# A change to a kernel

A Trainium2 kernel in raw Bass. Each change is traced through the code before it is run; then its result is given, and at the end why.

## The reference

~~~python
import numpy as np
import jax
import jax.numpy as jnp
def _softmax(x, axis=-1):
    return jax.nn.softmax(x, axis=axis)
def _gelu(x):
    return jax.nn.gelu(x, approximate=True)
def _silu(x):
    return jax.nn.silu(x)
def _sigmoid(x):
    return jax.nn.sigmoid(x)
def _layernorm(x, axis=-1, eps=1e-05):
    m = jnp.mean(x, axis=axis, keepdims=True)
    v = jnp.var(x, axis=axis, keepdims=True)
    return (x - m) / jnp.sqrt(v + eps)
def _scatter_add(tgt, idx, src, axis=0):
    return tgt.at[idx].add(src)
def _segment_sum(src, seg, n):
    return jax.ops.segment_sum(src, seg, n)
kernel_name = 'mk_adj_resnorm_d1_adj_r2_c253b2'
def setup_inputs(seed: int=0):
    np.random.seed(seed)
    _w = jnp.asarray
    def _rec_inputs():
        import jax
        import jax.numpy as jnp
        _gk = jax.random.key(seed)
        x = -0.0005207 + 1.001 * jax.random.normal(jax.random.fold_in(_gk, 1), (8192, 128), jnp.float32)
        _w = (1.0 + jnp.arange(8192, dtype=jnp.float32)) ** (-0.5)
        _w = _w / _w.mean()
        _pij = jnp.clip(0.00195312 * _w[:, None] * _w[None, :], 0.0, 1.0)
        _a = jax.random.uniform(jax.random.fold_in(_gk, 2), (8192, 8192)) < _pij
        adj = _a.astype(jnp.int32)
        return (x, adj)
    x, adj = _rec_inputs()
    def _L0_gnn_setup():
        import jax, jax.numpy as jnp
        import numpy as np
        ALPHA = 0.2
        MASK_VAL = -9000000000000000.0
        key = jax.random.key(seed)
        k1, k2, k3, k4 = jax.random.split(key, 4)
        N, Fin, Fout = (4096, 128, 128)
        h = jax.random.normal(k1, (N, Fin), dtype=jnp.float32)
        adj = jax.random.randint(k2, (N, N), 0, 2, dtype=jnp.int32)
        W = jax.random.normal(k3, (Fin, Fout), dtype=jnp.float32) * 0.06
        a = jax.random.normal(k4, (2 * Fout, 1), dtype=jnp.float32) * 0.06
        return {'h': h, 'adj': adj, 'W': W, 'a': a}
    _L0_gnn_all = _L0_gnn_setup()
    _L0_gnn_in = {k: v for k, v in _L0_gnn_all.items() if k in ('W', 'a')}
    del _L0_gnn_all
    return {'x': x, 'adj': adj, 'L0_gnn_W': _L0_gnn_in['W'], 'L0_gnn_a': _L0_gnn_in['a']}
def reference(x, adj, L0_gnn_W, L0_gnn_a):
    import jax
    import jax.numpy as jnp
    def _L0_gnn_ref(h, adj, W, a):
        import jax, jax.numpy as jnp
        import numpy as np
        ALPHA = 0.2
        MASK_VAL = -9000000000000000.0
        Fout = W.shape[1]
        Wh = h @ W
        a1, a2 = (a[:Fout, 0], a[Fout:, 0])
        e = (Wh @ a1)[:, None] + (Wh @ a2)[None, :]
        e = jnp.where(e > 0, e, ALPHA * e)
        e = jnp.where(adj > 0, e, MASK_VAL)
        attention = jax.nn.softmax(e, axis=1)
        h_prime = attention @ Wh
        return jax.nn.elu(h_prime)
    x = _layernorm(x + _L0_gnn_ref(x, adj, L0_gnn_W, L0_gnn_a), axis=-1)
    return x
_drawn_inputs = setup_inputs
def setup_inputs(seed=0):
    import zlib
    import numpy as np
    out = dict(_drawn_inputs(seed))
    spreads = {}
    factors = {}
    for name, (base, spread) in spreads.items():
        noise = np.random.default_rng([zlib.crc32(name.encode()), seed]).standard_normal(out[name].shape)
        drawn = base * np.exp(spread * noise) if base else spread * noise
        out[name] = jnp.asarray(drawn.astype(out[name].dtype))
    for name, factor in factors.items():
        out[name] = (out[name] * factor).astype(out[name].dtype)
    return out
~~~

## The kernel

This version passes the check below. Parts that the changes do not touch are left out, as marked.

~~~python
from contextlib import ExitStack
import concourse.bass as bass
from concourse import mybir
ALU = mybir.AluOpType
ACT = mybir.ActivationFunctionType
F32 = mybir.dt.float32
F16 = mybir.dt.float16
I32 = mybir.dt.int32
U8 = mybir.dt.uint8
F8 = mybir.dt.float8e4
AX = mybir.AxisListType
RMAX = bass.bass_isa.ReduceOp.max
P = 128
LEAK = 0.2
LN_EPS = 1e-5
TINY = 1e-30
V_TOP = 16384.0
MASKED = -9e15
NARROW = 8.0
def gat_kernel(nc, x, adj, W, a, out):
    N, D = x.shape
    assert D == P and N % 512 == 0
    RB = 4
    GROUP = RB * P
    NG = N // GROUP
    NC = N // P
    UC = 2
    SC = 4
    SLABS = NC // SC
    RING = 4
    MB = 6
    TB = 4
    DB = 4
    IB = 2
    PB = 4
    AHEAD = 2
    C1 = D + 1
    CW = D + 2
    XR = 4
    VQ = NC // SC
    SLAB = SC * GROUP
    with ExitStack() as ctx:
        def sb(name, shape, dt):
            return ctx.enter_context(nc.sbuf_tensor(name, shape, dt))
        def ps(name, shape, dt):
            return ctx.enter_context(nc.psum_tensor(name, shape, dt))
        def sem(name):
            return ctx.enter_context(nc.semaphore(name))
        slabs = sb("slabs", [P, RING * SLAB], I32)
        slab = [slabs[:, k * SLAB:(k + 1) * SLAB].rearrange("p (q h m) -> p q h m", q=2, h=2) for k in range(RING)]
        x_sign = sb("x_sign", [P, XR * GROUP], F32)
        x_bytes = x_sign[:, :].bitcast(U8)
        assert (IB + 2) * SLAB <= 4 * XR * GROUP
        mask_bytes = [sb(f"mask{k}", [P, SLAB], U8)[:, :] for k in range(MB - 2)]
        mask_bytes += [x_bytes[:, k * SLAB:(k + 1) * SLAB] for k in range(IB, IB + 2)]
        mask = [m.rearrange("p (q m h) -> p q h m", q=2, h=2) for m in mask_bytes]
        mask_rows = [m.bitcast(F16) for m in mask_bytes]
        mask_words = [m.rearrange("p (q m) -> p q m", q=2) for m in mask_rows]
        values = sb("values", [P, NC * 4 * C1], F16)
        V = values[:, :].rearrange("p (c k w) -> p c k w", k=4, w=C1)
        s_row = sb("s_row", [P, N], F32)
        neg_t = sb("neg_t", [P, NC], F32)
        alpha = sb("alpha", [P, NC], F32)
        beta = sb("beta", [P, NC], F32)
        ident = sb("ident", [P, P], F32)
        wh_max = sb("wh_max", [P, 1], F32)
        mean_wh = sb("mean_wh", [P, D], F32)
        shared = sb("shared", [P, NC * CW], F32)
        wh = shared[:, :].rearrange("p (c w) -> p c w", w=CW)
        W4 = SLAB // 4
        words = shared[:, :].bitcast(I32)
# ... lines 72 to 88 left out
        above = [x_sign[:, :].bitcast(U8)[:, k * SLAB:(k + 1) * SLAB] for k in range(IB)]
        above_words = [x_sign[:, :].bitcast(I32)[:, k * W4:(k + 1) * W4] for k in range(IB)]
# ... lines 91 to 97 left out
        T_MAX, WH_MAX, T_MIN_NEG, T_NEG, T_NEG_LEAK, WH_INV, TO_TOP, TO_MEAN, RANGE, NARROW_F = (
            slice(k, k + 1) for k in range(3, 13))
        gmax = sb("gmax", [P, NG], F32)
        ident_h = sb("ident_h", [P, P], F16)
        assert (2 * PB + DB) * W4 <= NC * CW
        swung_words = [words[:, (2 * PB + k) * W4:(2 * PB + k + 1) * W4] for k in range(DB)]
        scratch = sb("scratch", [P, 2 * RB * C1 + 6 * GROUP], F32)
        assert 2 * PB * W4 <= 2 * RB * C1 + 6 * GROUP
        first_words = scratch[:, :].bitcast(I32)
        def pos_words(g, k):
            return (words if g else first_words)[:, k * W4:(k + 1) * W4]
        def neg_words(g, k):
            return pos_words(g, PB + k)
        neg_part, mix = (scratch[:, k * RB * C1:(k + 1) * RB * C1].rearrange("p (r w) -> p r w", w=C1)
                         for k in range(2))
        wide = scratch[:, 2 * RB * C1:]
        x_res, fill, h, hneg, hpos, y_out = (
# ... lines 115 to 123 left out
        veps = sb("veps", [P, RB], F32)
        rstd = sb("rstd", [P, RB], F32)
        psT = [ps(f"psT{k}", [P, GROUP], F32) for k in range(TB)]
        turned = [psT[k][:, :].bitcast(F16).rearrange("p (c q m) -> p c q m", c=SC, q=2) for k in range(TB)]
        turned_words = [psT[k][:, :].bitcast(I32).rearrange("p (c q w) -> p c q w", c=SC, q=2) for k in range(TB)]
        swung = [m.bitcast(F16).rearrange("p (b w) -> p b w", w=P) for m in swung_words]
        def by_dma(n):
            return n >= SLABS and n % 2 == 1
        def pe_turns(n):
            return n + 1 if n < SLABS else SLABS + (n - SLABS) // 2 + 1
        def dma_turns(n):
            return (n - SLABS) // 2 % DB, (n - SLABS) // 2 // DB + 1
        def blocks_of(m):
            return m.rearrange("p (c q w) -> p c q w", c=SC, q=2)
        def turned_mask(n):
            if by_dma(n):
                return swung_words[dma_turns(n)[0]].rearrange("p (q c w) -> p c q w", c=SC, q=2)
            return turned_words[(pe_turns(n) - 1) % TB]
        def wait_turned(eng, n):
            if by_dma(n):
                slot, uses = dma_turns(n)
                eng.wait_ge(swung_landed[slot], 16 * uses)
            else:
                eng.wait_ge(psT_ready, pe_turns(n))
        acc = [ps(f"acc{r}", [P, 512], F32) for r in range(RB)]
        p_xt = [psT[2 * k][:, :] for k in range(2)]
        p_srow = [psT[2 * k + 1][:, :] for k in range(2)]
        p_mean = psT[3][:, 0:D]
# ... lines 152 to 156 left out
        swung_landed = [sem(f"swung_landed{k}") for k in range(DB)]
# ... lines 158 to 162 left out
        xt_ready = sem("xt_ready")
# ... lines 164 to 170 left out
        srow_copied = sem("srow_copied")
        gmax_ready = sem("gmax_ready")
        dve_step = sem("dve_step")
        pmax_in = sem("pmax_in")
        pmax_out = sem("pmax_out")
        bias_ready = sem("bias_ready")
        z_ready = sem("z_ready")
        q_ready = sem("q_ready")
        qs_ready = sem("qs_ready")
        high_act = sem("high_act")
        high_pool = sem("high_pool")
        low_parts = sem("low_parts")
        mask_ready = sem("mask_ready")
        psT_ready = sem("psT_ready")
        above_ready = sem("above_ready")
        pos_ready = sem("pos_ready")
        neg_ready = sem("neg_ready")
        slab_used = sem("slab_used")
# ... lines 189 to 216 left out
        def path_of(eng):
            eng.wait_ge(narrow_ready, 1)
            return eng.value_load(narrow[0:1, 0:1], min_val=0, max_val=1)
        def load_slab(eng, n):
            g, m, k = n // SLABS, n % SLABS, n % RING
            for q in range(2):
                eng.dma_start(slab[k][:, q, :, :], adj_pairs[:, 2 * g + q, :, m * SC * P:(m + 1) * SC * P]
                              ).then_inc(slab_landed[k], 16)
        block = ctx.enter_context(nc.Block())
        @block.sync
        def _(sp):
            def load_x(b, k, first):
                if not first:
                    sp.wait_ge(xt_ready, b * XR + k - XR + 1)
                sp.dma_start(x_nat[k], x_rows[:, bass.ds((b * XR + k) * RB, RB), :]).then_inc(x_landed[k], 16)
            for k in range(XR):
                load_x(0, k, True)
# ... lines 234 to 238 left out
            with sp.If(path_of(sp) == 1):
                sp.wait_ge(low_parts, VQ)
                sp.wait_ge(wt_ready, 3)
                for n in range(SLABS, NG * SLABS):
                    if by_dma(n):
                        slot, uses = dma_turns(n)
                        if uses > 1:
                            sp.wait_ge(neg_ready, n - 2 * DB + 1)
                        sp.wait_ge(mask_ready, n + 1)
                        sp.dma_start_transpose(swung[slot], mask_rows[n % MB]).then_inc(swung_landed[slot], 16)
            with sp.Else():
                for k in range(RING):
                    sp.wait_ge(slab_landed[k], 32)
                sp.wait_ge(mask_ready, AHEAD)
                sp.dma_start(adj_row, adj_rows[:, 0, :]).then_inc(row_landed, 16)
                with sp.Fori(1, NC) as i:
                    sp.wait_ge(scores_ready, i)
                    sp.dma_start(adj_row, adj_rows[:, bass.ds(i, 1), :]).then_inc(row_landed, 16)
            sp.wait_ge(out_stored, 16 * (NG + 1))
        @block.gpsimd
        def _(pool):
# ... lines 260 to 272 left out
            def high_values(m):
                cs = slice(m * SC, (m + 1) * SC)
                nc.gpsimd.tensor_tensor(V[:, cs, 2, :], wh[:, cs, 0:C1],
                                        q2[:, cs].unsqueeze(2).broadcast_to([P, SC, C1]), ALU.mult
                                        ).then_inc(high_pool, 1)
            for m in range(VQ):
                high_values(m)
            def rows(m):
                return m.unsqueeze(2).broadcast_to([P, RB, D])
            def number(k, shape):
                ap = numbers[:, k:k + 1]
                return ap.unsqueeze(2).broadcast_to(shape) if len(shape) == 3 else ap.broadcast_to(shape)
            tt = nc.gpsimd.tensor_tensor
            full, few = [P, RB, D], [P, RB]
            STEPS = 7
# ... lines 288 to 290 left out
                def chain(ins):
                    ins.then_inc(pool_step, 1)
                    n[0] += 1
                    pool.wait_ge(pool_step, base + n[0])
# ... lines 295 to 320 left out
        def _(act):
# ... lines 322 to 324 left out
            def turn_x(g, k):
                act.wait_ge(xt_ready, g + 1)
                if not (type(g) is int and g < 2):
                    act.wait_ge(wh_ready, g - 1)
                nc.scalar.copy(x_t[k][:, :], p_xt[k]).then_inc(xt_copied, 1)
            def keep_wh(g, k):
                act.wait_ge(wh_ready, g + 1)
                if not (type(g) is int and g < 2):
                    act.wait_ge(srow_ready, g - 1)
                half = p_wh[k][1].rearrange("p (c w) -> p c w", w=CW)
                nc.scalar.copy(s_cols[k][:, 2:4], half[:, :, D + 1]).then_inc(s_cols_act, 1)
                nc.scalar.copy(wh[:, bass.ds(g * RB + 2, 2), :], half).then_inc(wh_act, 1)
            def keep_s(g, k):
                act.wait_ge(srow_ready, g + 1)
                nc.scalar.copy(s_row[:, bass.ds(g * GROUP, GROUP)], p_srow[k]).then_inc(srow_copied, 1)
# ... lines 340 to 354 left out
            def normalize(n):
                act.wait_ge(slab_landed[n % RING], 32 * (n // RING + 1))
                if n >= MB:
                    wait_turned(act, n - MB)
                elif n >= MB - 2:
                    act.wait_ge(xt_ready, NG)
                nc.scalar.activation(mask[n % MB], slab[n % RING], ACT.Sign).then_inc(mask_ready, 1)
            def load_next(n):
                if n + RING < NG * SLABS:
                    act.wait_ge(mask_ready, n + 1)
                    load_slab(act, n + RING)
            for m in range(AHEAD):
                normalize(m)
            act.wait_ge(bias_ready, 2)
            nc.scalar.activation(q1[:, :], neg_t[:, :], ACT.Exp, bias=stat[:, T_NEG], scale=-1.0).then_inc(q_ready, 1)
            nc.scalar.activation(q2[:, :], neg_t[:, :], ACT.Exp, bias=stat[:, T_NEG_LEAK], scale=-LEAK).then_inc(q_ready, 1)
            def factors():
                act.wait_ge(z_ready, 2)
                nc.scalar.activation(alpha[:, :], zmin[:, :], ACT.Exp).then_inc(q_ready, 1)
                nc.scalar.activation(beta[:, :], zmax[:, :], ACT.Exp, scale=-1.0).then_inc(q_ready, 1)
            def high_values(m):
                if m == 0:
                    act.wait_ge(qs_ready, 2)
                for c in range(m * SC, (m + 1) * SC):
                    ins = nc.scalar.activation(V[:, c, 0, :], wh[:, c, 0:C1], ACT.Copy, scale=q1[:, c:c + 1])
                ins.then_inc(high_act, 1)
            def evacuate(g):
                if type(g) is not int or g > 0:
                    act.wait_ge(total_ready, g)
                for r in range(RB):
                    if r < RB - 1:
                        act.wait_ge(sums_done, (RB - 1) * g + r + 1)
                    else:
                        act.wait_ge(slab_used, SLABS * g + SLABS)
                    for part, k, factor in ((neg_part, 2, beta), (rest_part, 1, alpha)):
                        nc.scalar.activation(part[:, r, :], acc[r][:, k * C1:(k + 1) * C1], ACT.Copy,
                                             scale=factor[:, bass.ds(g * RB + r, 1)]).then_inc(part_ready, 1)
            def elu(g):
                act.wait_ge(h_ready, g + 1)
                nc.scalar.activation(hpos[:, :, :], h[:, :, :], ACT.Relu).then_inc(elu_parts, 1)
                nc.scalar.activation(hneg[:, :, :], h[:, :, :], ACT.Relu, scale=-1.0).then_inc(elu_parts, 1)
                act.wait_ge(elu_parts, 3 * g + 2)
                nc.scalar.activation(hneg[:, :, :], hneg[:, :, :], ACT.Exp, scale=-1.0).then_inc(elu_parts, 1)
            def store(g):
                act.wait_ge(y_ready, g + 1)
                act.dma_start(out_rows[:, bass.ds(g * RB, RB), :], y_out[:, :, :]).then_inc(out_stored, 16)
            def load_res(g):
                if type(g) is not int or g > 0:
                    act.wait_ge(res_ready, g)
                act.dma_start(x_res[:, :, :], x_rows[:, bass.ds(g * RB, RB), :]).then_inc(x_res_landed, 16)
            def group(g, first):
                for m in range(SLABS):
                    if first:
                        high_values(m)
                        if m == 0:
                            factors()
                    if m == 4 and not first:
                        evacuate(g - 1)
                        load_res(g - 1)
                    if m == 9 and not first:
                        elu(g - 1)
                    if m == 15 and not first:
                        store(g - 1)
                    n = g * SLABS + m + AHEAD
                    if n < NG * SLABS:
                        normalize(n)
                        load_next(n - 1)
            def general_rows(i):
                act.wait_ge(scores_ready, i + 1)
                nc.scalar.activation(score, score, ACT.Exp, bias=neg_max[:, 0:1]).then_inc(probs_ready, 1)
            def general_group(g):
                load_res(g)
                for r in range(RB):
                    general_rows(g * RB + r)
                elu(g)
                store(g)
            def last_group(g):
                for r in range(RB):
                    act.wait_ge(last_step, 2 * RB + r + 1)
                    nc.scalar.activation(hneg[:, r, :], hneg[:, r, :], ACT.Exp).then_inc(elu_parts, 1)
                for r in range(0, RB, 2):
                    act.wait_ge(y_ready, g + r + 2)
                    act.dma_start(out_rows[:, g * RB + r:g * RB + r + 2, :], y_out[:, r:r + 2, :]).then_inc(out_stored, 16)
# ... lines 438 to 453 left out
        def _(dve):
            chained = [0]
            def link(ins):
                ins.then_inc(dve_step, 1)
                chained[0] += 1
                dve.wait_ge(dve_step, chained[0])
# ... lines 460 to 464 left out
            def keep_wh(g, k):
                dve.wait_ge(wh_ready, g + 1)
                if not (type(g) is int and g < 2):
                    dve.wait_ge(srow_ready, g - 1)
                half = p_wh[k][0].rearrange("p (c w) -> p c w", w=CW)
                nc.vector.tensor_copy(s_cols[k][:, 0:2], half[:, :, D + 1]).then_inc(s_cols_dve, 1)
                nc.vector.tensor_copy(wh[:, bass.ds(g * RB, 2), :], half).then_inc(wh_dve, 1)
            def largest_wh(g):
                dve.wait_ge(wh_dve, g + 1)
                dve.wait_ge(wh_act, g + 1)
                nc.vector.tensor_reduce(gmax[:, bass.ds(g, 1)], wh[:, bass.ds(g * RB, RB), 0:D], AX.XY, ALU.max,
                                        apply_absolute_value=True).then_inc(gmax_ready, 1)
# ... lines 477 to 483 left out
            largest_wh(NG - 1)
            nc.vector.tensor_reduce(stat[:, 0:1], wh[:, :, D], AX.X, ALU.max).then_inc(pmax_in, 1)
            nc.vector.tensor_reduce(stat[:, 2:3], wh[:, :, D], AX.X, ALU.min, negate=True).then_inc(pmax_in, 1)
            dve.wait_ge(gmax_ready, NG)
            nc.vector.tensor_reduce(stat[:, 1:2], gmax[:, :], AX.X, ALU.max).then_inc(pmax_in, 1)
            link(nc.vector.tensor_scalar(neg_t[:, :], wh[:, :, D], -1.0, None, ALU.mult))
            dve.wait_ge(pmax_out, 1)
            nc.vector.tensor_scalar(stat[:, T_NEG], stat[:, T_MAX], -1.0, None, ALU.mult).then_inc(bias_ready, 1)
            nc.vector.tensor_scalar(stat[:, T_NEG_LEAK], stat[:, T_MAX], -LEAK, None, ALU.mult).then_inc(bias_ready, 1)
            link(nc.vector.tensor_scalar(wh_max[:, :], stat[:, WH_MAX], TINY, None, ALU.max))
            link(nc.vector.reciprocal(stat[:, WH_INV], wh_max[:, :]))
            link(nc.vector.tensor_scalar(stat[:, TO_TOP], stat[:, WH_INV], V_TOP, None, ALU.mult))
            link(nc.vector.tensor_scalar(wh[:, :, D], wh[:, :, D], 0.0, wh_max[:, 0:1], ALU.mult, ALU.add))
            dve.wait_ge(q_ready, 2)
            nc.vector.tensor_scalar(q1[:, :], q1[:, :], stat[:, TO_TOP], None, ALU.mult).then_inc(qs_ready, 1)
            nc.vector.tensor_scalar(q2[:, :], q2[:, :], stat[:, TO_TOP], None, ALU.mult).then_inc(qs_ready, 1)
            dve.wait_ge(qs_ready, 2)
            def low_values(m):
                dve.wait_ge(high_act, m + 1)
                dve.wait_ge(high_pool, m + 1)
                for c in range(m * SC, (m + 1) * SC):
                    for k, q in ((0, q1), (2, q2)):
                        ins = nc.vector.scalar_tensor_tensor(V[:, c, k + 1, :], wh[:, c, 0:C1], q[:, c:c + 1],
                                                             V[:, c, k, :], ALU.mult, ALU.subtract)
                ins.then_inc(low_parts, 1)
            def take_mean():
                dve.wait_ge(wt_ready, 3)
                nc.vector.tensor_scalar(mean_wh[:, :], p_mean, stat[:, TO_MEAN], None, ALU.mult).then_inc(mean_taken, 1)
            nc.vector.tensor_tensor(stat[:, RANGE], stat[:, T_MAX], stat[:, T_MIN_NEG], ALU.add).then_inc(dve_step, 1)
            nc.vector.tensor_scalar(z08[:, :], wh[:, :, D + 1], stat[:, T_MAX], 1.0 - LEAK, ALU.add,
                                    ALU.mult).then_inc(dve_step, 1)
            chained[0] += 2
            dve.wait_ge(dve_step, chained[0])
            nc.vector.tensor_scalar(stat[:, NARROW_F], stat[:, RANGE], NARROW, None, ALU.is_le).then_inc(dve_step, 1)
            nc.vector.tensor_scalar(zmin[:, :], z08[:, :], 0.0, None, ALU.min).then_inc(z_ready, 1)
            nc.vector.tensor_scalar(zmax[:, :], z08[:, :], 0.0, None, ALU.max).then_inc(z_ready, 1)
            nc.vector.tensor_scalar(stat[:, TO_MEAN], stat[:, WH_INV], 1.0 / N, None, ALU.mult).then_inc(dve_step, 1)
            chained[0] += 2
            dve.wait_ge(dve_step, chained[0])
            nc.vector.tensor_copy(narrow[:, :], stat[:, NARROW_F]).then_inc(narrow_ready, 1)
            dve.wait_ge(srow_copied, NG)
            dve.wait_ge(xt_ready, NG)
            def compare(g, n, c0, m):
                for c in range(SC):
                    ins = nc.vector.tensor_scalar(above[m % IB][:, c * GROUP:(c + 1) * GROUP],
                                                  s_row[:, g * GROUP:(g + 1) * GROUP],
                                                  neg_t[:, c0 + c:c0 + c + 1], None, ALU.is_gt)
                ins.then_inc(above_ready, 1)
            def split(g, n):
                dve.wait_ge(above_ready, n + 1)
                wait_turned(dve, n)
                if n >= PB:
                    dve.wait_ge(slab_used, n - PB + 1)
                nc.vector.tensor_tensor(blocks_of(pos_words(g, n % PB)), turned_mask(n), blocks_of(above_words[n % IB]),
                                        ALU.bitwise_and).then_inc(pos_ready, 1)
            def rest(g, n):
                dve.wait_ge(pos_ready, n + 1)
                nc.vector.tensor_tensor(blocks_of(neg_words(g, n % PB)), turned_mask(n), blocks_of(pos_words(g, n % PB)),
                                        ALU.bitwise_xor).then_inc(neg_ready, 1)
            def combine(g, blocks=range(RB)):
                for r in blocks:
                    dve.wait_ge(part_ready, 2 * (RB * g + r) + 2)
                    nc.vector.scalar_tensor_tensor(mix[:, r, :], acc[r][:, 0:C1], alpha[:, bass.ds(g * RB + r, 1)],
                                                   neg_part[:, r, :], ALU.mult, ALU.add).then_inc(mix_ready, 1)
            def total(g):
                dve.wait_ge(mix_ready, RB * g + RB)
                nc.vector.tensor_tensor(mix[:, :, :], mix[:, :, :], rest_part[:, :, :], ALU.add).then_inc(total_ready, 1)
                dve.wait_ge(total_ready, g + 1)
            def invert(g):
                dve.wait_ge(mix_ready, RB * g + RB)
                nc.vector.tensor_scalar(empty[:, :], mix[:, :, D], 0.0, None, ALU.is_equal).then_inc(inverse_ready, 1)
                nc.vector.scalar_tensor_tensor(den[:, :], mix[:, :, D], 0.0, mix[:, :, D], ALU.is_equal,
                                               ALU.add).then_inc(den_ready, 1)
                dve.wait_ge(den_ready, g + 1)
                nc.vector.reciprocal(rden[:, :], den[:, :]).then_inc(inverse_ready, 1)
            def statistics(g):
                dve.wait_ge(res_ready, g + 1)
                for r in range(RB):
                    nc.vector.bn_stats(bn[:, r, :], h[:, r, :]).then_inc(bn_done, 1)
            def aggregate():
                for r in range(RB):
                    ins = nc.vector.bn_aggr(mv[:, r, :], bn[:, r, :])
                ins.then_inc(mv_ready, 1)
            def group(g, first, last=False):
                for m in range(SLABS):
                    n = g * SLABS + m
                    if m == 2 and not first:
                        combine(g - 1)
                    if m == 11 and not first:
                        dve.wait_ge(bn_done, RB * g)
                    if first:
                        low_values(m)
                    split(g, n)
                    if m + 1 < SLABS:
                        compare(g, n + 1, (m + 1) * SC, m + 1)
                    elif not last:
                        compare(g + 1, n + 1, 0, 0)
                    rest(g, n)
                    if first and m == 0:
                        take_mean()
                    if not first:
                        if m == 2:
                            total(g - 1)
                        if m == 3:
                            invert(g - 1)
                        if m == 10:
                            statistics(g - 1)
                        if m == 11:
                            aggregate()
            def general_turns(i, first, out_of):
                with dve.Fori(0, NC // RB) as q:
                    dve.wait_ge(turn_ready, i * (NC // RB) + q + 1)
                    out_of(q).then_inc(turn_copied, 1)
            def general_rows(i):
                step = 3 * i
                dve.wait_ge(row_landed, 16 * (i + 1))
                nc.vector.tensor_scalar(cap, adj_row, 0.0, -0.5, ALU.is_gt, ALU.add)
                nc.vector.tensor_scalar(leaky[:, :], t_row, wh[:, bass.ds(i, 1), D + 1], None,
                                        ALU.add).then_inc(score_step, 1)
                dve.wait_ge(score_step, step + 1)
                nc.vector.scalar_tensor_tensor(leaky[:, :], leaky[:, :], LEAK, leaky[:, :], ALU.mult,
                                               ALU.max).then_inc(score_step, 1)
                dve.wait_ge(score_step, step + 2)
                nc.vector.scalar_tensor_tensor(score, cap, -2.0 * MASKED, leaky[:, :], ALU.mult,
                                               ALU.min).then_inc(score_step, 1)
                dve.wait_ge(score_step, step + 3)
                nc.vector.tensor_reduce(neg_max[:, :], score, AX.X, ALU.max, negate=True).then_inc(scores_ready, 1)
                general_turns(i + 1, False, lambda q: nc.vector.tensor_copy(x_t[0][:, :], p_xt[0]))
            def general_sums(g):
                for r in range(RB):
                    i = g * RB + r
                    general_rows(i)
                    dve.wait_ge(sums_ready, i + 1)
                    nc.vector.tensor_copy(mix[:, r, :], acc[0][:, 0:C1]).then_inc(mix_ready, 1)
            def general_group(g):
                general_sums(g)
                invert(g)
                statistics(g)
                dve.wait_ge(bn_done, RB * g + RB)
                nc.vector.tensor_copy(spare[:, :], neg_max[:, :])
                aggregate()
            def last_group(g):
# ... lines 626 to 640 left out
                for r in range(RB):
                    dve.wait_ge(elu_parts, 3 * g + r + 1)
                    nc.vector.scalar_tensor_tensor(hpos[:, r, :], hneg[:, r, :], -1.0, h[:, r, :],
                                                   ALU.add, ALU.max).then_inc(last_step, 1)
                dve.wait_ge(x_res_landed, 16 * (g + 1))
                for r in range(RB):
# ... lines 647 to 655 left out
                for r in range(RB):
                    nc.vector.tensor_scalar(y_out[:, r, :], h[:, r, :], mv[:, r, 0:1], rstd[:, r:r + 1],
                                            ALU.subtract, ALU.mult).then_inc(y_ready, 1)
            compare(0, 0, 0, 0)
            path = path_of(dve)
            with dve.If(path == 1):
                group(0, True)
# ... lines 663 to 666 left out
            with dve.Else():
                dve.wait_ge(high_pool, VQ)
                take_mean()
                nc.vector.memset(wh[:, :, D], 1.0).then_inc(ones_col, 1)
                nc.vector.memset(wh_max[:, :], 1.0).then_inc(ones_col, 1)
                general_turns(0, True, lambda q: nc.vector.tensor_scalar(
                    t_row[:, bass.ds(q * GROUP, GROUP)], p_xt[0], -1.0, None, ALU.mult))
                dve.wait_ge(turn_copied, NC // RB)
                general_group(0)
                with dve.Fori(1, NG - 1) as g:
# ... lines 677 to 680 left out
        def _(pe):
# ... lines 682 to 684 left out
            def turn_x(b, i):
                g, k = b * XR + i, i % 2
                pe.wait_ge(x_landed[i], 16 * (b + 1))
                if not (type(g) is int and g < 2):
                    pe.wait_ge(xt_copied, g - 1)
                for r in range(RB):
                    ins = nc.tensor.transpose(p_xt[k][:, r * P:(r + 1) * P], x_nat[i][:, r, :], ident[:, :])
                ins.then_inc(xt_ready, 1)
            def project_x(g, k):
                pe.wait_ge(xt_copied, g + 1)
                if not (type(g) is int and g < 2):
                    pe.wait_ge(wh_dve, g - 1)
                    pe.wait_ge(wh_act, g - 1)
                    pe.wait_ge(s_cols_dve, g - 1)
                    pe.wait_ge(s_cols_act, g - 1)
                for r in range(RB):
                    ins = mm(p_wh[k][r // 2][:, (r % 2) * CW:(r % 2 + 1) * CW], x_t[k][:, r * P:(r + 1) * P],
                             w_in[:, :], start=True, stop=True)
                ins.then_inc(wh_ready, 1)
            def turn_s(g, k):
                pe.wait_ge(s_cols_dve, g + 1)
                pe.wait_ge(s_cols_act, g + 1)
                if not (type(g) is int and g < 2):
                    pe.wait_ge(srow_copied, g - 1)
                for r in range(RB):
                    ins = nc.tensor.transpose(p_srow[k][:, r * P:(r + 1) * P],
                                              s_cols[k][:, r:r + 1].broadcast_to([P, P]), ident[:, :])
                ins.then_inc(srow_ready, 1)
# ... lines 713 to 732 left out
            pe.wait_ge(wh_act, NG)
            pe.wait_ge(srow_copied, NG)
            pe.wait_ge(xt_copied, NG)
            def sum_values(chunks):
                for c in chunks:
                    ins = mm(p_mean, ones[:, :], wh[:, c, 0:D], start=(c == 0), stop=(c == NC - 1))
                if chunks[-1] == NC - 1:
                    ins.then_inc(wt_ready, 1)
            def transposes(n, chunks=range(SC)):
                k = (pe_turns(n) - 1) % TB
                for c in chunks:
                    for q in range(2):
                        ins = nc.tensor.transpose(turned[k][:, c, q, :], mask_words[n % MB][:, q, c * P:(c + 1) * P],
                                                  ident_h[:, :])
                if chunks[-1] == SC - 1:
                    ins.then_inc(psT_ready, 1)
            def products(g, m, taken, turns=None):
                pos, neg = (pick(g, m % PB).bitcast(F8) for pick in (pos_words, neg_words))
                by_chunk = [(c, r) for c in range(UC) for r in range(RB)]
                by_block = [(c, r) for r in range(RB) for c in range(UC)]
                for half in range(0, SC, UC):
                    begins = m == 0 and half == 0
                    ends = m == SLABS - 1 and half == SC - UC
                    for c, r in by_block if begins or ends else by_chunk:
                        start, stop = begins and c == 0, ends and c == UC - 1
                        if start and taken is not None:
                            pe.wait_ge(mix_ready, taken + r)
                            transposes(turns, range(r * SC // RB, (r + 1) * SC // RB))
                        at = ((half + c) * RB + r) * P
                        values_of = V[:, m * SC + half + c, :, :]
                        mm(acc[r][:, 0:2 * C1], pos[:, at:at + P], values_of[:, 0:2, :],
                           start=start, stop=False, skip_group_check=True)
                        for k in (2, 3):
                            ins = mm(acc[r][:, 2 * C1:3 * C1], neg[:, at:at + P], values_of[:, k, :],
                                     start=False, stop=stop and k == 3, skip_group_check=True)
                        if stop and r < RB - 1:
                            ins.then_inc(sums_done, 1)
                ins.then_inc(slab_used, 1)
            def step(n, m, first, taken):
                if n == 3:
                    pe.wait_ge(mean_taken, 1)
                if n < SLABS + AHEAD:
                    pe.wait_ge(low_parts, n - AHEAD + 1)
                if not by_dma(n):
                    pe.wait_ge(mask_ready, n + 1)
                pe.wait_ge(neg_ready, n - AHEAD + 1)
                if m == AHEAD and not first:
                    products((n - AHEAD) // SLABS, 0, taken, n)
# ... lines 781 to 784 left out
            QUADS = NC // RB
            def general_t():
                for q in range(QUADS):
                    if q:
                        pe.wait_ge(turn_copied, q)
                    for k in range(RB):
                        c = q * RB + k
                        ins = nc.tensor.transpose(p_xt[0][:, k * P:(k + 1) * P],
                                                  neg_t[:, c:c + 1].broadcast_to([P, P]), ident[:, :])
                    ins.then_inc(turn_ready, 1)
            def general_rows(i):
                pe.wait_ge(probs_ready, i + 1)
                for q in range(QUADS):
                    pe.wait_ge(turn_copied, (i + 1) * QUADS + q)
                    for k in range(RB):
                        c = q * RB + k
                        ins = nc.tensor.transpose(p_xt[0][:, k * P:(k + 1) * P], score[:, c * P:(c + 1) * P],
                                                  ident[:, :])
                    ins.then_inc(turn_ready, 1)
                    pe.wait_ge(turn_copied, (i + 1) * QUADS + q + 1)
                    if q == 0 and not (type(i) is int and i == 0):
                        pe.wait_ge(mix_ready, i)
                    for k in range(RB):
                        c = q * RB + k
                        ins = mm(acc[0][:, 0:C1], x_t[0][:, k * P:(k + 1) * P], wh[:, c, 0:C1],
                                 start=(c == 0), stop=(c == NC - 1))
                ins.then_inc(sums_ready, 1)
            sum_values(range(NC // 2))
            for m in range(AHEAD):
                pe.wait_ge(mask_ready, m + 1)
                transposes(m)
            sum_values(range(NC // 2, NC))
            path = path_of(pe)
            with pe.If(path == 1):
# ... lines 819 to 823 left out
                for m in range(AHEAD):
                    pe.wait_ge(neg_ready, NG * SLABS - AHEAD + m + 1)
                    products(NG - 1, SLABS - AHEAD + m, None)
            with pe.Else():
# ... lines 828 to 832 left out
_INS = ["x", "adj", "L0_gnn_W", "L0_gnn_a"]
def kernel(**inputs):
# ... lines 835 to 840 left out
    for name in _INS:
        a = _np.ascontiguousarray(inputs[name])
        arrays[f"in_{name}_dram"] = a
        args.append(nc.dram_tensor(f"in_{name}_dram", a.shape, _mybir.dt.from_np(a.dtype), kind="ExternalInput").ap())
    shape = inputs["x"].shape
    args.append(nc.dram_tensor("out_0_dram", shape, _mybir.dt.float32, kind="ExternalOutput").ap())
# ... lines 847 to 850 left out
~~~

## The check

Each version is built for the chip and then run in the instruction-level simulator with its race detector on. The run must end, and the outputs must be finite and agree with the reference within bounds. A version can fail by a data race, a semaphore race, a deadlock, NaN or inf, wrong values, a read of memory that it has not written, or a refusal by the build. The simulator fills memory that was never written with NaN and refuses most reads of bytes that still belong to an earlier tile. The race detector takes semaphore waits and drains, with what follows from them, as order. Queue order serves between TensorE's matmuls and transposes, except in the row-tile case below; on another engine it does not order a compute instruction's write after an earlier compute instruction's read, whatever the distance. It also counts as data races, when nothing orders them, two engines on one PSUM bank and 32-partition quadrant, reads included; two matmuls from different row tiles of one tiling mode into one bank and quadrant; and two Pool instructions in which different Q7 cores both read or both write the same 16 partitions, the cores being counted from each operand's start partition. A wait on an engine's compute instruction covers its earlier compute instructions. Most reads of SBUF or PSUM bytes last written under another tensor's name are refused, padding included.

## Change 1, to the kernel above

~~~diff
--- before.py
+++ after.py
@@ -28,12 +28,18 @@
     SC = 4
     SLABS = NC // SC
     RING = 4
-    MB = 6
+    MB = 4
+    KB = 6
     TB = 4
     DB = 4
+    SIDE_BITS = (0x01010101, 0x02020202)
+    STEEP = 1e30
     IB = 2
     PB = 4
     AHEAD = 2
+    PACK_LEAD = 4
+    NORM_LEAD = 6
+    FIRST_DMA = 32
     C1 = D + 1
     CW = D + 2
     XR = 4
@@ -48,18 +54,21 @@
             return ctx.enter_context(nc.semaphore(name))
         slabs = sb("slabs", [P, RING * SLAB], I32)
         slab = [slabs[:, k * SLAB:(k + 1) * SLAB].rearrange("p (q h m) -> p q h m", q=2, h=2) for k in range(RING)]
+        mask_bytes = [sb(f"mask{k}", [P, SLAB], U8) for k in range(MB)]
+        mask = [m[:, :].rearrange("p (q m h) -> p q h m", q=2, h=2) for m in mask_bytes]
+        mask_ints = [m[:, :].bitcast(I32).rearrange("p (q w) -> p q w", q=2) for m in mask_bytes]
         x_sign = sb("x_sign", [P, XR * GROUP], F32)
-        x_bytes = x_sign[:, :].bitcast(U8)
-        assert (IB + 2) * SLAB <= 4 * XR * GROUP
-        mask_bytes = [sb(f"mask{k}", [P, SLAB], U8)[:, :] for k in range(MB - 2)]
-        mask_bytes += [x_bytes[:, k * SLAB:(k + 1) * SLAB] for k in range(IB, IB + 2)]
-        mask = [m.rearrange("p (q m h) -> p q h m", q=2, h=2) for m in mask_bytes]
-        mask_rows = [m.bitcast(F16) for m in mask_bytes]
-        mask_words = [m.rearrange("p (q m) -> p q m", q=2) for m in mask_rows]
+        x_ints = x_sign[:, :].bitcast(I32)
+        W8 = SLAB // 8
+        assert 4 * IB * SLAB // 16 + (KB - 2) * W8 <= XR * GROUP
+        packed = [sb(f"packed{k}", [P, W8], I32)[:, :] for k in range(2)]
+        packed += [x_ints[:, IB * SLAB // 4 + k * W8:IB * SLAB // 4 + (k + 1) * W8] for k in range(KB - 2)]
+        packed_words = [m.bitcast(F16) for m in packed]
         values = sb("values", [P, NC * 4 * C1], F16)
         V = values[:, :].rearrange("p (c k w) -> p c k w", k=4, w=C1)
         s_row = sb("s_row", [P, N], F32)
         neg_t = sb("neg_t", [P, NC], F32)
+        steep_t = sb("steep_t", [P, NC], F32)
         alpha = sb("alpha", [P, NC], F32)
         beta = sb("beta", [P, NC], F32)
         ident = sb("ident", [P, P], F32)
@@ -99,15 +108,17 @@
             slice(k, k + 1) for k in range(3, 13))
         gmax = sb("gmax", [P, NG], F32)
         ident_h = sb("ident_h", [P, P], F16)
-        assert (2 * PB + DB) * W4 <= NC * CW
-        swung_words = [words[:, (2 * PB + k) * W4:(2 * PB + k + 1) * W4] for k in range(DB)]
         scratch = sb("scratch", [P, 2 * RB * C1 + 6 * GROUP], F32)
         assert 2 * PB * W4 <= 2 * RB * C1 + 6 * GROUP
         first_words = scratch[:, :].bitcast(I32)
+        assert 2 * PB * W4 + DB * W8 <= NC * CW
+        swung_words = [words[:, 2 * PB * W4 + k * W8:2 * PB * W4 + (k + 1) * W8] for k in range(DB)]
         def pos_words(g, k):
             return (words if g else first_words)[:, k * W4:(k + 1) * W4]
         def neg_words(g, k):
             return pos_words(g, PB + k)
+        def sides(words_of):
+            return words_of.rearrange("p (c q w) -> p q c w", c=SC, q=2)
         neg_part, mix = (scratch[:, k * RB * C1:(k + 1) * RB * C1].rearrange("p (r w) -> p r w", w=C1)
                          for k in range(2))
         wide = scratch[:, 2 * RB * C1:]
@@ -124,20 +135,18 @@
         veps = sb("veps", [P, RB], F32)
         rstd = sb("rstd", [P, RB], F32)
         psT = [ps(f"psT{k}", [P, GROUP], F32) for k in range(TB)]
-        turned = [psT[k][:, :].bitcast(F16).rearrange("p (c q m) -> p c q m", c=SC, q=2) for k in range(TB)]
-        turned_words = [psT[k][:, :].bitcast(I32).rearrange("p (c q w) -> p c q w", c=SC, q=2) for k in range(TB)]
-        swung = [m.bitcast(F16).rearrange("p (b w) -> p b w", w=P) for m in swung_words]
+        turned = [psT[k][:, 0:GROUP // 2].bitcast(F16).rearrange("p (c m) -> p c m", c=SC) for k in range(TB)]
+        turned_words = [psT[k][:, 0:GROUP // 2].bitcast(I32).rearrange("p (c w) -> p c w", c=SC) for k in range(TB)]
+        swung = [m.bitcast(F16).rearrange("p (c w) -> p c w", c=SC) for m in swung_words]
         def by_dma(n):
-            return n >= SLABS and n % 2 == 1
+            return n >= FIRST_DMA and n % 2 == 1
         def pe_turns(n):
-            return n + 1 if n < SLABS else SLABS + (n - SLABS) // 2 + 1
+            return n + 1 if n < FIRST_DMA else FIRST_DMA + (n - FIRST_DMA) // 2 + 1
         def dma_turns(n):
-            return (n - SLABS) // 2 % DB, (n - SLABS) // 2 // DB + 1
-        def blocks_of(m):
-            return m.rearrange("p (c q w) -> p c q w", c=SC, q=2)
+            return (n - FIRST_DMA) // 2 % DB, (n - FIRST_DMA) // 2 // DB + 1
         def turned_mask(n):
             if by_dma(n):
-                return swung_words[dma_turns(n)[0]].rearrange("p (q c w) -> p c q w", c=SC, q=2)
+                return swung_words[dma_turns(n)[0]].rearrange("p (c w) -> p c w", c=SC)
             return turned_words[(pe_turns(n) - 1) % TB]
         def wait_turned(eng, n):
             if by_dma(n):
@@ -145,6 +154,8 @@
                 eng.wait_ge(swung_landed[slot], 16 * uses)
             else:
                 eng.wait_ge(psT_ready, pe_turns(n))
+        def up_to(n, lead, ramp):
+            return min(NG * SLABS, n + 1 + min(lead, AHEAD + max(0, n - ramp)))
         acc = [ps(f"acc{r}", [P, 512], F32) for r in range(RB)]
         p_xt = [psT[2 * k][:, :] for k in range(2)]
         p_srow = [psT[2 * k + 1][:, :] for k in range(2)]
@@ -174,6 +185,7 @@
         pmax_in = sem("pmax_in")
         pmax_out = sem("pmax_out")
         bias_ready = sem("bias_ready")
+        steep_ready = sem("steep_ready")
         z_ready = sem("z_ready")
         q_ready = sem("q_ready")
         qs_ready = sem("qs_ready")
@@ -182,7 +194,9 @@
         low_parts = sem("low_parts")
         mask_ready = sem("mask_ready")
         psT_ready = sem("psT_ready")
-        above_ready = sem("above_ready")
+        above_dve = sem("above_dve")
+        above_act = sem("above_act")
+        pack_ready = sem("pack_ready")
         pos_ready = sem("pos_ready")
         neg_ready = sem("neg_ready")
         slab_used = sem("slab_used")
@@ -239,13 +253,13 @@
             with sp.If(path_of(sp) == 1):
                 sp.wait_ge(low_parts, VQ)
                 sp.wait_ge(wt_ready, 3)
-                for n in range(SLABS, NG * SLABS):
+                for n in range(FIRST_DMA, NG * SLABS):
                     if by_dma(n):
                         slot, uses = dma_turns(n)
                         if uses > 1:
                             sp.wait_ge(neg_ready, n - 2 * DB + 1)
-                        sp.wait_ge(mask_ready, n + 1)
-                        sp.dma_start_transpose(swung[slot], mask_rows[n % MB]).then_inc(swung_landed[slot], 16)
+                        sp.wait_ge(pack_ready, n + 1)
+                        sp.dma_start_transpose(swung[slot], packed_words[n % KB]).then_inc(swung_landed[slot], 16)
             with sp.Else():
                 for k in range(RING):
                     sp.wait_ge(slab_landed[k], 32)
@@ -355,9 +369,7 @@
             def normalize(n):
                 act.wait_ge(slab_landed[n % RING], 32 * (n // RING + 1))
                 if n >= MB:
-                    wait_turned(act, n - MB)
-                elif n >= MB - 2:
-                    act.wait_ge(xt_ready, NG)
+                    act.wait_ge(pack_ready, n - MB + 1)
                 nc.scalar.activation(mask[n % MB], slab[n % RING], ACT.Sign).then_inc(mask_ready, 1)
             def load_next(n):
                 if n + RING < NG * SLABS:
@@ -378,6 +390,17 @@
                 for c in range(m * SC, (m + 1) * SC):
                     ins = nc.scalar.activation(V[:, c, 0, :], wh[:, c, 0:C1], ACT.Copy, scale=q1[:, c:c + 1])
                 ins.then_inc(high_act, 1)
+            def compare(g, m, n):
+                if n >= IB:
+                    act.wait_ge(pos_ready, 2 * (n - IB + 1))
+                for c in range(SC // 2, SC):
+                    ins = nc.scalar.activation(above[m % IB][:, c * GROUP:(c + 1) * GROUP],
+                                               s_row[:, g * GROUP:(g + 1) * GROUP], ACT.Relu,
+                                               bias=steep_t[:, m * SC + c:m * SC + c + 1], scale=STEEP)
+                ins.then_inc(above_act, 1)
+            act.wait_ge(srow_copied, NG)
+            act.wait_ge(xt_ready, NG)
+            act.wait_ge(steep_ready, 1)
             def evacuate(g):
                 if type(g) is not int or g > 0:
                     act.wait_ge(total_ready, g)
@@ -415,10 +438,11 @@
                         elu(g - 1)
                     if m == 15 and not first:
                         store(g - 1)
-                    n = g * SLABS + m + AHEAD
-                    if n < NG * SLABS:
-                        normalize(n)
-                        load_next(n - 1)
+                    compare(g, m, g * SLABS + m)
+                    n = g * SLABS + m
+                    for i in range(up_to(n - 1, NORM_LEAD, SLABS), up_to(n, NORM_LEAD, SLABS)):
+                        normalize(i)
+                        load_next(i - 1)
             def general_rows(i):
                 act.wait_ge(scores_ready, i + 1)
                 nc.scalar.activation(score, score, ACT.Exp, bias=neg_max[:, 0:1]).then_inc(probs_ready, 1)
@@ -486,6 +510,7 @@
             nc.vector.tensor_reduce(stat[:, 2:3], wh[:, :, D], AX.X, ALU.min, negate=True).then_inc(pmax_in, 1)
             dve.wait_ge(gmax_ready, NG)
             nc.vector.tensor_reduce(stat[:, 1:2], gmax[:, :], AX.X, ALU.max).then_inc(pmax_in, 1)
+            nc.vector.tensor_scalar(steep_t[:, :], wh[:, :, D], STEEP, None, ALU.mult).then_inc(steep_ready, 1)
             link(nc.vector.tensor_scalar(neg_t[:, :], wh[:, :, D], -1.0, None, ALU.mult))
             dve.wait_ge(pmax_out, 1)
             nc.vector.tensor_scalar(stat[:, T_NEG], stat[:, T_MAX], -1.0, None, ALU.mult).then_inc(bias_ready, 1)
@@ -523,23 +548,36 @@
             nc.vector.tensor_copy(narrow[:, :], stat[:, NARROW_F]).then_inc(narrow_ready, 1)
             dve.wait_ge(srow_copied, NG)
             dve.wait_ge(xt_ready, NG)
-            def compare(g, n, c0, m):
-                for c in range(SC):
+            def pack(n):
+                dve.wait_ge(mask_ready, n + 1)
+                if n >= KB:
+                    wait_turned(dve, n - KB)
+                low, high = mask_ints[n % MB][:, 0, :], mask_ints[n % MB][:, 1, :]
+                nc.vector.scalar_tensor_tensor(packed[n % KB], high, 1, low, ALU.logical_shift_left,
+                                               ALU.bitwise_or).then_inc(pack_ready, 1)
+            def compare(g, c0, m):
+                for c in range(SC // 2):
                     ins = nc.vector.tensor_scalar(above[m % IB][:, c * GROUP:(c + 1) * GROUP],
                                                   s_row[:, g * GROUP:(g + 1) * GROUP],
-                                                  neg_t[:, c0 + c:c0 + c + 1], None, ALU.is_gt)
-                ins.then_inc(above_ready, 1)
+                                                  neg_t[:, c0 + c:c0 + c + 1], 255.0, ALU.is_gt, ALU.mult)
+                ins.then_inc(above_dve, 1)
             def split(g, n):
-                dve.wait_ge(above_ready, n + 1)
+                dve.wait_ge(above_dve, n + 1)
+                dve.wait_ge(above_act, n + 1)
                 wait_turned(dve, n)
                 if n >= PB:
                     dve.wait_ge(slab_used, n - PB + 1)
-                nc.vector.tensor_tensor(blocks_of(pos_words(g, n % PB)), turned_mask(n), blocks_of(above_words[n % IB]),
-                                        ALU.bitwise_and).then_inc(pos_ready, 1)
+                for q in range(2):
+                    nc.vector.scalar_tensor_tensor(sides(pos_words(g, n % PB))[:, q], turned_mask(n), SIDE_BITS[q],
+                                                   sides(above_words[n % IB])[:, q], ALU.bitwise_and,
+                                                   ALU.bitwise_and).then_inc(pos_ready, 1)
             def rest(g, n):
-                dve.wait_ge(pos_ready, n + 1)
-                nc.vector.tensor_tensor(blocks_of(neg_words(g, n % PB)), turned_mask(n), blocks_of(pos_words(g, n % PB)),
-                                        ALU.bitwise_xor).then_inc(neg_ready, 1)
+                for q in range(2):
+                    dve.wait_ge(pos_ready, 2 * n + q + 1)
+                    ins = nc.vector.scalar_tensor_tensor(sides(neg_words(g, n % PB))[:, q], turned_mask(n),
+                                                         SIDE_BITS[q], sides(pos_words(g, n % PB))[:, q],
+                                                         ALU.bitwise_and, ALU.bitwise_xor)
+                ins.then_inc(neg_ready, 1)
             def combine(g, blocks=range(RB)):
                 for r in blocks:
                     dve.wait_ge(part_ready, 2 * (RB * g + r) + 2)
@@ -575,9 +613,11 @@
                         low_values(m)
                     split(g, n)
                     if m + 1 < SLABS:
-                        compare(g, n + 1, (m + 1) * SC, m + 1)
+                        compare(g, (m + 1) * SC, m + 1)
                     elif not last:
-                        compare(g + 1, n + 1, 0, 0)
+                        compare(g + 1, 0, 0)
+                    for i in range(up_to(n - 1, PACK_LEAD, SLABS + 2), up_to(n, PACK_LEAD, SLABS + 2)):
+                        pack(i)
                     rest(g, n)
                     if first and m == 0:
                         take_mean()
@@ -656,7 +696,9 @@
                 for r in range(RB):
                     nc.vector.tensor_scalar(y_out[:, r, :], h[:, r, :], mv[:, r, 0:1], rstd[:, r:r + 1],
                                             ALU.subtract, ALU.mult).then_inc(y_ready, 1)
-            compare(0, 0, 0, 0)
+            for m in range(AHEAD):
+                pack(m)
+            compare(0, 0, 0)
             path = path_of(dve)
             with dve.If(path == 1):
                 group(0, True)
@@ -739,11 +781,10 @@
                 if chunks[-1] == NC - 1:
                     ins.then_inc(wt_ready, 1)
             def transposes(n, chunks=range(SC)):
-                k = (pe_turns(n) - 1) % TB
                 for c in chunks:
-                    for q in range(2):
-                        ins = nc.tensor.transpose(turned[k][:, c, q, :], mask_words[n % MB][:, q, c * P:(c + 1) * P],
-                                                  ident_h[:, :])
+                    ins = nc.tensor.transpose(turned[(pe_turns(n) - 1) % TB][:, c, :],
+                                              packed_words[n % KB][:, c * P:(c + 1) * P],
+                                              ident_h[:, :])
                 if chunks[-1] == SC - 1:
                     ins.then_inc(psT_ready, 1)
             def products(g, m, taken, turns=None):
@@ -774,7 +815,7 @@
                 if n < SLABS + AHEAD:
                     pe.wait_ge(low_parts, n - AHEAD + 1)
                 if not by_dma(n):
-                    pe.wait_ge(mask_ready, n + 1)
+                    pe.wait_ge(pack_ready, n + 1)
                 pe.wait_ge(neg_ready, n - AHEAD + 1)
                 if m == AHEAD and not first:
                     products((n - AHEAD) // SLABS, 0, taken, n)
@@ -811,7 +852,7 @@
                 ins.then_inc(sums_ready, 1)
             sum_values(range(NC // 2))
             for m in range(AHEAD):
-                pe.wait_ge(mask_ready, m + 1)
+                pe.wait_ge(pack_ready, m + 1)
                 transposes(m)
             sum_values(range(NC // 2, NC))
             path = path_of(pe)
~~~

### Trace

1. The hunks, in order.
- Constants: MB 6 to 4, new KB=6, PACK_LEAD=4, NORM_LEAD=6, FIRST_DMA=32, SIDE_BITS, STEEP.
- Buffers: four own mask tensors, `packed` with six slots (two own, four in `x_sign`), `steep_t`, and half-size `swung_words` and `turned`.
- `up_to` and the semaphores `steep_ready`, `above_dve`, `above_act`, `pack_ready` are new.
- Sync: transposing DMAs start at 32, read `packed_words` and wait `pack_ready`.
- ACT: `normalize` waits `pack_ready`; a new `compare` does half of `above`; the group loop normalizes by `up_to`.
- DVE: `steep_t`, `pack`, half of `compare`, and `split` and `rest` as two instructions each.
- PE: one transpose per chunk from `packed`, with waits on `pack_ready`.

2. Sizes. N=8192 gives NG=16, NC=64, SLABS=16, SLAB=2048, W4=512, W8=256. In `x_sign` (2048 words), `above` takes 2 × 2048 bytes = words 0..1023, and packed slots 2..5 take 1024 + 4×256 = 2048. They are disjoint and fit exactly. In `shared`, 4096 + 4×256 = 5120 words of 8320. The SBUF total cannot be formed, but growth is small: two masks of 2 KiB leave `x_sign`, two packed tensors add 2 KiB, and `steep_t` adds 256 bytes.

3. Do the layouts agree? A packed word holds q=0 in bit 0 and q=1 in bit 1 of each byte. A chunk is 128 fp16, so `turned` is 4×128 fp16 = 256 words, `(c w)` with w=64. `sides` gives [P, c, 64] per q, which matches. Rows of side q=1 now carry byte 0x02 instead of 0x01, so numerator and denominator of those rows scale together. `turned_mask` is the only PSUM input of each instruction, which the Trainium skill allows. In raw-bit mode the skill says an immediate is a raw 32-bit pattern; how the builder encodes the integer is not printed. Closes on layout.

4. Half of `above` from ACT. `Relu(STEEP*s + steep_t)` is positive when s+t>0, and a huge value goes to a uint8. The Trainium skill does not say how that cast saturates. Near zero the two branches of the leaky slope agree, so rounding there is harmless. `steep_t` reads `wh[:, :, D]`, which is later overwritten by the `wh_max` line; the `link` of `neg_t` between them covers the earlier read.

5. Reuse of `above`. ACT waits `pos_ready >= 2*(n-IB+1)`: for n=2 that is 2, both halves of split 0. DVE's compare n+1 follows `rest(n-1)`, which waited for both halves of split n-1. Split waits for both `above_dve` and `above_act` at n+1. Both writers follow `xt_ready >= NG`, so x has been read. Closed.

6. Reuse of `mask` and `packed`. `normalize(n)` waits `pack_ready >= n-3`, the pack of n-4, the previous user of that slot. `pack(n)` waits `mask_ready >= n+1` and `wait_turned(n-6)`. At lead 4, step n packs n+4 and needs turn n-2, already met by split n-2. In `psT`, PE's `neg_ready >= n-1` frees a slot last used at n-4 or earlier. Closed.

7. Do the leads leave ACT and DVE able to proceed? First trips: ACT at n=0 runs `up_to(-1)`=2 to `up_to(0)`=3, so it normalizes 2. DVE at n=0 packs 2, after split 0. Split 0 needs ACT's compare 0, which precedes the normalize. Group 0 has lead 2 on both sides and no waits on evacuation, so it runs.

8. Group 1, ACT counts, `up_to(n, 6, 16)`: n=16 gives 16+1+2=19; n=17 gives 17+1+3=21; n=18 gives 18+1+4=23; n=19 gives 19+1+5=25. So at n=19 (m=3) ACT normalizes 23 and 24. `normalize(24)` waits `pack_ready >= 24-4+1 = 21`, which is pack 20.

9. Group 1, DVE counts, `up_to(n, 4, 18)`: n=17 gives 17+1+2=20, so packs through 19 are done by the end of step 17. n=18 gives 18+1+2=21, so pack 20 stands in step 18, after `split(g, n)`.

10. What comes before that in DVE step 18? It is m=2 of g=1, not first: `if m == 2 and not first: combine(g - 1)` stands at the top. `combine(0)` waits `part_ready >= 2` for r=0. `part_ready` is incremented, in the printed lines, only in ACT's `evacuate`, and ACT calls it at `if m == 4 and not first`, which is n=20.

11. Does ACT reach n=20? At n=19 `compare` waits `pos_ready >= 36`, splits 0..17, which DVE finished before blocking. `normalize(23)` waits 20, packs 0..19, met. `normalize(24)` waits 21 and only 20 have been posted. ACT stops there, before the m=4 evacuation. DVE stops in `combine(0)`, before pack 20. Neither can move, whatever PE, Pool or the DMAs do.

12. Could another source break the cycle? `pack` is called only for the first AHEAD slabs and in the DVE group loop, so pack 20 has no other place. The left-out lines around the group calls may hide call arguments, but `first` is true only for the shown `group(0, True)`, and the loop body is printed. For later groups the cycle is absent: at n=16g+2 DVE has packed through n+3, and ACT at m=3 normalizes n+7, which needs pack n+3. Only the ramp of group 1 falls short, by one pack. In the old code ACT at n=19 normalized 21 and waited for turn 15, long done, so this wait is new.

13. Weighing. The ACT uint8 cast and the integer immediates remain uncertain, yet neither is shown to fail. No race is seen in the new accesses. The cross wait of steps 8 to 11 holds on every schedule, in the narrow path; the input weights are small (0.06), and the path with masks as slabs is the one this kernel is built for. The run is expected to stop with ACT at `normalize(24)` and DVE at `combine(0)`: a deadlock.

Verdict before the run: it deadlocks (chance of passing: 4 in 100).

### Result

The version deadlocked.

~~~text
DeadlockException: Deadlock detected!
simulate(): machine quiescent with 51 timeline(s) still parked — deadlock:
  core 0 I-132: parked on SemWait { wait: SyncWait { sync_type: semaphore, id: 144, ant_name: Some("pack_ready"), wait_mode: sem_ge_imm, wait_value: Some(34), wait_reg: None }, receive_overhead_ns: 0 }
  core 0 I-4056: parked on SemWait { wait: SyncWait { sync_type: semaphore, id: 158, ant_name: Some("part_ready"), wait_mode: sem_ge_imm, wait_value: Some(2), wait_reg: None }, receive_overhead_ns: 7 }
  core 0 I-518: parked on SemWait { wait: SyncWait { sync_type: semaphore, id: 162, ant_name: Some("inverse_ready"), wait_mode: sem_ge_imm, wait_value: Some(2), wait_reg: None }, receive_overhead_ns: 35 }
[cut]
~~~

## Trying a fix

Steps 8 to 11 found it: `part_ready` 2 is DVE's `combine(0)`; `pack_ready` 34 is SP's slab 33; `inverse_ready` 2 is likely Pool. ACT's 21 is likely in the cut. Delaying the `NORM_LEAD` ramp one slab removes `normalize(24)` from n=19, keeping both leads.

~~~diff
--- before.py
+++ after.py
@@ -441,5 +441,5 @@
                     compare(g, m, g * SLABS + m)
                     n = g * SLABS + m
-                    for i in range(up_to(n - 1, NORM_LEAD, SLABS), up_to(n, NORM_LEAD, SLABS)):
+                    for i in range(up_to(n - 1, NORM_LEAD, SLABS + 1), up_to(n, NORM_LEAD, SLABS + 1)):
                         normalize(i)
                         load_next(i - 1)
~~~

At n=19 `up_to` becomes 24, so ACT needs only pack 19, posted in DVE step 17, and reaches `evacuate(0)`. At n=20 and n=21 it needs packs 21 and 23, from DVE steps 19 and 20, whose masks are ready. Later groups need pack 16g+5 and have it. No space is added. The uint8 cast, the integer immediates and the transposing DMAs from slab 33 remain the hidden risks. Chance of passing: 77 in 100.

The patched version passed the check.

The run confirms that the patched version ends within the bounds without the deadlock; it was not run on a chip. The patch cures the fault by removing the cyclic wait, and it keeps both leads. It gives up one slab of ACT's lead from n=17 to n=20. Starting DVE's pack ramp at `SLABS` would also put pack 20 before step 18, but this was not run.

## Why change 1 failed

The deciding order is in the code: a wait can never be met when the engine that posts its increment must first wait, directly or through other engines, for work that the waiter does only after that wait. Before the change, `normalize` at that trip needed only a turn already made. A chip would hang too; the Trainium skill's page on debugging hangs lists unsatisfiable waits as a cause.

The trace in hindsight. Steps 8 to 11 decided it, and their counts hold. Step 12's later-group check also recounts: at ACT's m=3 the needed pack is exactly the last one that DVE posts before its `combine`. Those groups, like group 1 with the patch, have no pack to spare. The parked wait in `combine(0)` confirms the narrow path, which step 13 only guessed from the weights.

The doubts of steps 3 and 4, the integer immediates and the uint8 output of `Relu`, stand in the patched version too, so they do not fail this check; the chip's cast was not run. Step 12's reading of the group calls touched left-out lines.

To carry over. When a change lets one engine run ahead by a ramped lead, tabulate for each trip the highest index it needs and the other engine's posted count, especially just before a trip where that other engine waits for work the first does only later.
